# A change to a kernel

A Trainium2 kernel in raw Bass. Each change is traced through the code before it is run; then its result is given, and at the end why.

## The inputs

From the reference program:

~~~python
kernel_name = 'mk_seq_preln_d1_jaxref_r8_e99c20'
~~~

The reference program's inputs, by name, type and shape:

~~~text
L0_attn_hidden_size: float32 [2, 1024, 512]
L0_attn_Wq_c: float32 [192, 512]
L0_attn_bq_c: float32 [192]
L0_attn_Wq_up: float32 [6144, 192]
L0_attn_bq_up: float32 [6144]
L0_attn_Wkv_c: float32 [128, 512]
L0_attn_bkv_c: float32 [128]
L0_attn_Wkv_up: float32 [8192, 64]
L0_attn_bkv_up: float32 [8192]
L0_attn_Wo: float32 [512, 128]
L0_attn_bo: float32 [512]
L0_ffn_k0: bool [512, 512]
L0_ffn_s0: float32 []
L0_ffn_k1: bool [512, 512]
L0_ffn_s1: float32 []
L0_ffn_k2: bool [512, 512]
L0_ffn_s2: float32 []
~~~

## The kernel

This version passes the check below. Parts that the changes do not touch are left out, as marked.

~~~python
from contextlib import ExitStack
from functools import partial
import numpy as np
import concourse.bass as bass
from concourse import mybir
F32 = mybir.dt.float32
F32R = mybir.dt.float32r
F16 = mybir.dt.float16
U8 = mybir.dt.uint8
I32 = mybir.dt.int32
ACT = mybir.ActivationFunctionType
ALU = mybir.AluOpType
AX = mybir.AxisListType
ds = bass.ds
P = 128
NH = 32
NOPE, ROPE, VH = 128, 64, 128
QHEAD = NOPE + ROPE
QL, KVL = 192, 64
QB = QL - P
# ... lines 21 to 25 left out
BLK = 512
NB = TOK // BLK
UN = BLK // P
KEYT = SEQ // P
NG = NB * NH
# ... lines 31 to 35 left out
R_BK = R_WK + KVL
# ... lines 37 to 39 left out
HG = 4
# ... lines 41 to 43 left out
def f32(ap):
    return ap.bitcast(F32)
def prepare(nc, dram, keep):
    with ExitStack() as ctx:
        sb = lambda n, s, d=F32: ctx.enter_context(nc.sbuf_tensor(n, s, d))
        ps = lambda n: ctx.enter_context(nc.psum_tensor(n, [P, 512], F32))
# ... lines 50 to 56 stand in the diff
        x_all = sb("x_all", [P, TT, HID])
        xn, xnH, xnL = keep["x0"], sb("xnH", [P, KT, BLK], F32R), sb("xnL", [P, KT, BLK], F32R)
        cT = xn[0:NH].rearrange("p t d -> p (t d)")
        wl = sb("w_latent", [P, KT, 3 * P])
# ... lines 61 to 64 left out
        wsum, rooted, root, reach = (sb(n, s) for n, s in (("w_squares", [P, 2, 1 + NH // HG]), ("root_of", [P, 4]), ("roots", [P, 4]), ("q_reach", [P, 2])))
        junk = [sb(f"squares{i}", [P, HG, P]) for i in range(2)]
# ... lines 67 to 71 left out
        kvf, qaf, qbf = sb("kvf", [P, BLK]), sb("qaf", [P, BLK]), sb("qbf", [P, BLK])
        psA, psB, psC = ps("psA"), ps("psB"), ps("psC")
        psT = [ps("psT0"), ps("psT1")]
        psN = ps("psN")
        psE, psF = ps("psE"), ps("psF")
# ... lines 77 to 84 stand in the diff
        proj_done, proj_out, latent_low, n_done, n_high, n_out = (
            sem(n) for n in ("proj_done", "proj_out", "latent_low", "n_done", "n_high", "n_out"))
        wabs_ready, bound_done, bound_out, power_out, scale_out, k_scaled = (
            sem(n) for n in ("wabs_ready", "bound_done", "bound_out", "power_out", "scale_out", "k_scaled"))
        qbound_done, q_step, reach_done, term_turned, top_spread, squared, wsum_clear, roots_out, c_ready = (
            sem(n) for n in ("qbound_done", "q_step", "reach_done", "term_turned", "top_spread", "squared", "wsum_clear",
                             "roots_out", "c_ready"))
        wc_high, wc_ready, bsum_done, bsum_out, cT_done, cT_out, c_done = (
            sem(n) for n in ("wc_high", "wc_ready", "bsum_done", "bsum_out", "cT_done", "cT_out", "c_done"))
        groups = NH // HG
        W = 66
        B0 = UN * KVL
        REACH, TERM, TOP = 3, 6, 7
        vA = psE[:, 0:HG * W].rearrange("p (h c) -> p h c", c=W)
        vB = psF[:, 0:HG * W].rearrange("p (h c) -> p h c", c=W)
        ident = keep["ident"]
        block = ctx.enter_context(nc.Block())
        def turns(eng, head, turn):
            head(0)
            with eng.Fori(0, NB - 1) as n:
                turn(n, n + 1)
            turn(NB - 1, None)
        @block.gpsimd
        def _(pool):
            for free in (emptied, proj_out, latent_low, n_out, split_done, xn_used, xnL_ready, xnL_ready, *split_out):
                pool.sem_inc(free, 1)
            nc.gpsimd.memset(ident[:], 0.0).then_inc(const, 1)
            nc.gpsimd.memset(ones[:], 1.0).then_inc(const, 1)
            nc.gpsimd.memset(eps[:], EPS).then_inc(const, 1)
            nc.gpsimd.memset(scales[:], SCALE).then_inc(const, 1)
            nc.gpsimd.memset(ones_all[:], 1.0).then_inc(const, 1)
            pool.sem_inc(squared, 1)
            pool.wait_ge(const, 5)
            nc.gpsimd.affine_select(out=ident[:], in_=ident[:], compare_op=ALU.not_equal, fill=1.0, base=0,
                                    pattern=[[-1, P]], channel_multiplier=1).then_inc(const, 1)
            pool.wait_ge(wlH_ready, 1)
            pool.wait_ge(xn_ready, UN)
            for j in range(3):
                c = slice(j * P, (j + 1) * P)
                nc.gpsimd.tensor_tensor(wlL[:, :, c], wl[:, :, c], f32(wlH[:, :, c]), ALU.subtract).then_inc(wlL_ready, 1)
            def scale_rope(n, i):
                pool.wait_ge(raw_in[i], 16 * n + 16)
                pool.wait_ge(split_done, 2 * n + i + 1)
                nc.gpsimd.tensor_tensor(full[:, :, :, KVL:P], raw[i][:, :, R_QR:R_N].rearrange("p h (s c) -> p h s c", s=2),
                                        scales[:], ALU.mult).then_inc(rope_done, 1)
            def low_latents(n, which):
                tok = ds(n * BLK, BLK)
                for j in which:
                    src, rows, part = ((kvf, P, "kvT"), (qaf, P, "qa"), (qbf, P, "qb"))[j]
                    pool.wait_ge(proj_out, 3 * n + j + 2)
                    high = keep[part + "H"][0:rows, tok]
# ... lines 136 to 143 stand in the diff
                scale_rope(n, 1)
            scale_rope(NB - 1, 0)
            low_latents(NB - 1, (0,))
            scale_rope(NB - 1, 1)
            low_latents(NB - 1, (1, 2))
        @block.sync
        def _(sp):
            def load(g, i):
                sp.dma_start(raw[i][:], dram["raw"][g].rearrange("p (h c) -> p h c", h=HG)).then_inc(raw_in[i], 16)
            def load_x(n):
                sp.wait_ge(x_in, 16 * n)
                sp.dma_start(x_all[:, UN * n:UN * (n + 1), :],
# ... lines 156 to 162 stand in the diff
            sp.dma_start(wl[:], dram["wlT"].rearrange("(k p) c -> p k c", p=P)).then_inc(w_in, 16)
            sp.dma_start(pb[:], dram["pb"]).then_inc(w_in, 16)
            load_x(1)
            load(0, 0)
            load(1, 1)
            sp.dma_start(bqr[P - ROPE:P, :], dram["bqrT"]).then_inc(bias_in, 16)
            load_x(2)
# ... lines 170 to 178 stand in the diff
                store(groups - 2 + i, i)
# ... lines 180 to 186 stand in the diff
            mm = nc.tensor.matmul
            def turned(n, tiles):
                for t in tiles:
                    pe.wait_ge(xnL_ready, UN * n + t + 1)
# ... lines 191 to 194 left out
            def project(n, which):
# ... lines 196 to 198 left out
                for j in which:
                    out, c = (psA, psB, psC)[j], slice(j * P, (j + 1) * P)
# ... lines 201 to 206 left out
            def absorb(n, i):
                pe.wait_ge(raw_in[i], 16 * n + 16)
                pe.wait_ge(emptied, 2 * n + i + 1)
                for h in range(HG):
# ... lines 211 to 213 left out
                last.then_inc(absorbed, 1)
            def head(n):
                pe.wait_ge(const, 6)
# ... lines 217 to 221 left out
            def turn_back(n):
                for u in range(UN):
                    last = nc.tensor.transpose(psN[:, u * KVL:(u + 1) * KVL], kvf[0:KVL, u * P:(u + 1) * P], ident[0:KVL, 0:KVL])
                last.then_inc(n_done, 1)
            def turn(n, nxt):
                if nxt is None:
# ... lines 228 to 238 left out
                else:
                    project(n, range(3))
                    turned(nxt, (0, 1))
# ... lines 242 to 244 left out
                if nxt is not None:
                    turned(nxt, (2, 3))
                turn_back(n)
                if nxt is not None:
                    absorb(n, 1)
            turns(pe, head, turn)
            pe.wait_ge(wc_ready, 1)
            pe.wait_ge(q_step, 1)
            mm(psA[0:NH, 0:1], bqk[:], ones[:], start=True, stop=True).then_inc(bsum_done, 1)
            banks = (psT[0], psT[1], psE, psF)
            for n in range(NB):
                tok, out = slice(n * BLK, (n + 1) * BLK), banks[n][0:NH, :]
# ... lines 257 to 272 left out
            for n in range(NB):
                pe.wait_ge(cT_out, n + 1)
                for t in range(UN * n, UN * (n + 1)):
                    last = nc.tensor.transpose(psA[:, t * NH:(t + 1) * NH], cT[:, t * P:(t + 1) * P], ident[0:NH, 0:NH])
            last.then_inc(c_done, 1)
        @block.scalar
        def _(act):
# ... lines 280 to 287 left out
            def read_absorbed(n, i):
                g = 2 * n + i
                act.wait_ge(absorbed, g + 1)
                act.wait_ge(split_done, g + 1)
                heads = ds(g * HG, HG)
                nc.scalar.activation(full[:, :, 0, 0:KVL], vA[:, :, 0:KVL], ACT.Copy, scale=SCALE)
                nc.scalar.activation(full[0:QB, :, 1, 0:KVL], vB[0:QB, :, 0:KVL], ACT.Copy, scale=SCALE)
                nc.scalar.activation(wcA[:, heads], vA[:, :, KVL], ACT.Copy, scale=SCALE)
                nc.scalar.activation(wcB[0:QB, heads], vB[0:QB, :, KVL], ACT.Copy, scale=SCALE)
                nc.scalar.activation(keep["beff"][0:KVL, heads], vB[QB:P, :, KVL + 1], ACT.Copy,
                                     scale=SCALE).then_inc(emptied, 1)
            def head(n):
                act.wait_ge(const, 5)
                nc.scalar.activation(bsum[:], eps[:], ACT.Sqrt)
                deviation(n)
                act.wait_ge(w_in, 32)
                nc.scalar.activation(wlH[:], wl[:], ACT.Copy).then_inc(wlH_ready, 1)
                nc.scalar.activation(wabs[:, :, 0:P], wl[:, :, 0:P], ACT.Abs).then_inc(wabs_ready, 1)
                nc.scalar.activation(pbabs[:], pb[:], ACT.Abs).then_inc(wabs_ready, 1)
                read_turned(n, range(UN))
                nc.scalar.activation(wabs[:, :, P:3 * P], wl[:, :, P:3 * P], ACT.Square).then_inc(wabs_ready, 1)
                act.wait_ge(wsum_clear, 3)
# ... lines 310 to 318 stand in the diff
                for j in which:
                    out, src, hi = ((kvf, psA, "kvTH"), (qaf, psB, "qaH"), (qbf, psC, "qbH"))[j]
                    act.wait_ge(proj_done, 3 * n + j + 1)
                    if j == 0:
# ... lines 323 to 326 left out
            def turn(n, nxt):
                if nxt is not None:
                    deviation(nxt)
                act.wait_ge(n_out, n + 1)
                act.wait_ge(latent_low, 3 * n + 1)
                if nxt is not None:
                    read_projected(n, range(3))
                    read_turned(nxt, (0, 1))
                    read_absorbed(n, 0)
                    squares(2 * n - 1, 1)
                    read_turned(nxt, (2, 3))
# ... lines 338 to 348 left out
            turns(act, head, turn)
            act.wait_ge(bsum_done, 1)
            nc.scalar.activation(bsum[0:NH, :], psA[0:NH, 0:1], ACT.Copy).then_inc(bsum_out, 1)
# ... lines 352 to 354 left out
            for n, out in enumerate((psT[0], psT[1], psE, psF)):
                act.wait_ge(cT_done, n + 1)
                nc.scalar.activation(cT[:, n * BLK:(n + 1) * BLK], out[0:NH, :], ACT.Identity,
                                     bias=bsum[0:NH, :]).then_inc(cT_out, 1)
        @block.vector
        def _(dve):
            v = nc.vector
            def norm(n):
                rows = lambda t: x_all[:, ds(UN * n + t, 1), :].rearrange("p o d -> p (o d)")
                dve.wait_ge(x_half if isinstance(n, int) else x_in, 16 * n + 16)
                v.memset(spare[:], 0.0)
                for t in range(UN):
                    if t == 2 and isinstance(n, int):
                        dve.wait_ge(x_in, 16)
# ... lines 369 to 377 left out
                for t in range(UN):
                    v.tensor_scalar(xn[:, t, :], rows(t), mv[:, t, 0:1], rstd[:, t:t + 1],
                                    ALU.subtract, ALU.mult).then_inc(xn_ready, 1)
            def low_turned(n, tiles):
                for t in tiles:
                    dve.wait_ge(xnH_ready, UN * n + t + 1)
                    at = (slice(None), slice(None), slice(t * P, (t + 1) * P))
                    v.tensor_tensor(xnL[at], psT[t % 2][:].rearrange("p (k c) -> p k c", k=KT), f32(xnH[at]),
                                    ALU.subtract).then_inc(xnL_ready, 1)
            def split_absorbed(n, i):
                g = 2 * n + i
                heads = ds(g * HG, HG)
                dve.wait_ge(raw_in[i], 16 * n + 16)
                v.scalar_tensor_tensor(out=bqk[:, heads], in0=raw[i][:, :, R_BK], scalar=SCALE,
                                       in1=raw[i][:, :, R_BQ], op0=ALU.mult, op1=ALU.mult)
                dve.wait_ge(rope_done, g + 1)
# ... lines 394 to 407 stand in the diff
                v.scalar_tensor_tensor(out=bound[:, 0:1], in0=psN[:, B0:B0 + 1], scalar=NORM_MAX, in1=pbabs[:, 0:1],
                                       op0=ALU.mult, op1=ALU.add).then_inc(bound_out, 1)
                dve.wait_ge(bound_out, 1)
                v.tensor_scalar(bound[:, 0:1], bound[:, 0:1], TINY, None, ALU.max).then_inc(bound_out, 1)
# ... lines 412 to 416 left out
                v.tensor_scalar(kinv[:], power[:], 2.0 ** -14, None, ALU.mult)
                v.tensor_scalar(keep["inv"][0:KVL, :], power[0:KVL, :], 2.0 ** -14, None, ALU.mult)
                v.tensor_scalar(keep["inv"][KVL:P, :], power[0:KVL, :], 2.0 ** -14, None, ALU.mult)
                dve.wait_ge(scale_out, 1)
                v.tensor_scalar(scale[:], scale[:], 2.0 ** 14, None, ALU.mult).then_inc(scale_out, 1)
                dve.wait_ge(scale_out, 2)
                v.tensor_scalar(kbias[:], pb[:, 0:1], scale[:, 0:1], None, ALU.mult).then_inc(k_scaled, 1)
            def reach_of_queries():
# ... lines 425 to 427 left out
                v.scalar_tensor_tensor(out=bound[:, 1:3], in0=root[:, 0:2], scalar=NORM_MAX, in1=pbabs[:, 1:3],
                                       op0=ALU.mult, op1=ALU.add).then_inc(scale_out, 1)
                dve.wait_ge(scale_out, 3)
                v.tensor_tensor(reach[:, 1:2], root[:, 3:4], bound[:, 2:3], ALU.mult).then_inc(scale_out, 1)
                dve.wait_ge(scale_out, 4)
                v.scalar_tensor_tensor(out=reach[:, 0:1], in0=root[:, 2:3], scalar=bound[:, 1:2], in1=reach[:, 1:2],
                                       op0=ALU.mult, op1=ALU.add).then_inc(q_step, 1)
            def scale_of_queries():
                dve.wait_ge(bias_in, 16)
                v.tensor_scalar(keep["beff"][KVL:P, :], bqr[KVL:P, :], SCALE, None, ALU.mult).then_inc(q_step, 1)
# ... lines 438 to 441 left out
                v.scalar_tensor_tensor(out=term[:], in0=psN[:, B0 + 1:B0 + 2], scalar=btop[:, 0:1], in1=kinv[:],
                                       op0=ALU.add, op1=ALU.mult).then_inc(q_step, 1)
# ... lines 444 to 451 left out
                v.tensor_scalar(keep["unscale"][:], qpower[:], 2.0 ** -14, None, ALU.mult).then_inc(q_step, 1)
# ... lines 453 to 455 left out
                v.tensor_tensor(keep["qscale"][:], qpower[:], kinv[:], ALU.mult).then_inc(q_step, 1)
                dve.wait_ge(q_step, 12)
                v.tensor_scalar(keep["beff"][:], keep["beff"][:], keep["qscale"][:, 0:1], None, ALU.mult)
# ... lines 459 to 462 left out
            def turn(n, nxt):
                if nxt is not None:
                    norm(nxt)
                if nxt is not None:
                    low_turned(nxt, (0, 1))
                split_absorbed(n, 0)
                if nxt is not None:
                    low_turned(nxt, (2, 3))
                split_absorbed(n, 1)
                if nxt is None:
                    dve.wait_ge(qbound_done, 1)
                    v.tensor_copy(rooted[:, 0:2], psT[0][:, 0:2]).then_inc(q_step, 1)
                    dve.wait_ge(emptied, groups + 1)
                    v.tensor_copy(wcAH[:], wcA[:]).then_inc(wc_high, 1)
                    v.tensor_copy(wcBHL[0:QB, :], wcB[0:QB, :]).then_inc(wc_high, 1)
                    dve.wait_ge(wc_high, 2)
                    v.tensor_tensor(wcAL[:], wcA[:], f32(wcAH[:]), ALU.subtract)
                    v.tensor_tensor(wcBHL[QB:P, :], wcB[0:QB, :], f32(wcBHL[0:QB, :]), ALU.subtract).then_inc(wc_ready, 1)
                dve.wait_ge(n_done, n + 1)
                four = psN[:, 0:UN * KVL].rearrange("p (u c) -> p u c", u=UN)
                kvn = keep["kvn"][:, ds(UN * n, UN), :]
                v.tensor_copy(kvn[:, :, 0:KVL], four).then_inc(n_high, 1)
                dve.wait_ge(n_high, n + 1)
                v.tensor_tensor(kvn[:, :, KVL:P], four, kvn[:, :, 0:KVL], ALU.subtract).then_inc(n_out, 1)
            turns(dve, head, turn)
# ... lines 488 to 490 left out
            v.tensor_copy(keep["c_all"][:].rearrange("p (n h u) -> p n u h", n=NB, h=NH),
                          psA[:].rearrange("p (n u h) -> p n u h", n=NB, h=NH)).then_inc(c_ready, 1)
            dve.wait_ge(c_ready, 1)
# ... lines 494 to 505 stand in the diff
        qeL = [sb(f"qeL{i}", [P, BLK], F16) for i in range(3)]
        halves = [sb(f"halves{i}", [P, 2, SEQ], F16) for i in range(UN)]
        PT = [sb(f"PT{i}", [P, 2 * KEYT, BLK], F16) for i in range(2)]
        wvs = sb("wv_scaled", [KVL, VH])
        onorm, onormH, onormL = (keep[n] for n in ("onorm", "onormH", "onormL"))
        row = [sb(f"recip_row{i}", [P, BLK]) for i in range(2)]
        mx, shift, rs, recip = (sb(n, [P, 2 * UN]) for n in ("mx", "shift", "rs", "recip"))
        row1, one2, sized = sb("row1", [P, KT, 2]), sb("one2", [P, 2]), sb("sized", [P, 2])
        bv, ones = sb("bv", [NH, VH]), sb("ones_row", [NH, BLK])
        unit = sb("unit_tile", [P, VH])
# ... lines 516 to 531 stand in the diff
        block = ctx.enter_context(nc.Block())
        def steps(eng, body, after=2):
            for g in range(NG):
                body(g, g // NH, g % NH, g % 2)
            for g in range(NG, NG + after):
# ... lines 537 to 553 stand in the diff
                             transpose=True).then_inc(turned[u], 16)
            def body(g, b, h, par):
                if exists(g):
                    if g >= 2:
# ... lines 558 to 563 stand in the diff
            copied = sem("wv_copied")
            nc.gpsimd.memset(ones[:], 1.0).then_inc(ones_set, 1)
            nc.gpsimd.memset(unit[:], 1.0).then_inc(ones_set, 1)
            pool.wait_ge(ones_set, 2)
            nc.gpsimd.tensor_scalar(unit[:], unit[:], keep["inv"][:], None, ALU.mult).then_inc(ones_set, 1)
            pool.wait_ge(ones_set, 3)
            row, row2 = keep["row"], keep["row2"]
            def rows():
                nc.gpsimd.memset(keep["eps4"][:], EPS)
                nc.gpsimd.memset(row[:], 1.0).then_inc(row_ready, 1)
                pool.wait_ge(row_ready, 1)
                nc.gpsimd.affine_select(out=row[:], in_=row[:], compare_op=ALU.is_ge, fill=INH, base=EXC - 1,
                                        pattern=[[-P, KT]], channel_multiplier=-1).then_inc(row_ready, 1)
                pool.wait_ge(row_ready, 2)
                nc.gpsimd.tensor_scalar(row2[:, :, 0], row[:], 2.0, None, ALU.mult).then_inc(row_ready, 1)
                nc.gpsimd.tensor_scalar(row2[:, :, 1], row[:], -1.0, None, ALU.mult).then_inc(row_ready, 1)
            def signed_rows():
                pool.wait_ge(sign_ready, 2)
                pool.wait_ge(row_ready, 4)
                nc.gpsimd.tensor_scalar(row1[:], row2[:], keep["sign"][:, 1:2], None, ALU.mult).then_inc(row_ready, 1)
                pool.wait_ge(row_ready, 5)
                nc.gpsimd.tensor_scalar(row1[:], row1[:], 2.0 ** -8, None, ALU.mult).then_inc(row_ready, 1)
                nc.gpsimd.tensor_scalar(one2[:, 0:1], keep["sign"][:, 0:1], 2.0, None, ALU.mult).then_inc(row_ready, 1)
                nc.gpsimd.tensor_scalar(one2[:, 1:2], keep["sign"][:, 0:1], -1.0, None, ALU.mult).then_inc(row_ready, 1)
            def weights(j, k):
                pool.wait_ge(row_ready, 8)
                twice, minus = ((one2[:, 0:1], one2[:, 1:2]), (row1[:, k, 0:1], row1[:, k, 1:2]),
                                (row2[:, k, 0:1], row2[:, k, 1:2]))[j]
                nc.gpsimd.tensor_scalar(keep[f"w{j}"][:, k, :], keep["flags"][:, j, k, :], twice, minus, ALU.mult, ALU.add)
            def biased(t):
                nc.gpsimd.tensor_tensor(keep["x0"][:, t, :], keep["x0"][:, t, :], keep["bo"][:], ALU.add).then_inc(bo_added, 1)
            ahead = {20 + t: partial(biased, t) for t in range(UN)} | {28: rows, 36: signed_rows}
            ahead |= {40 + 2 * (KT * j + k): partial(weights, j, k) for j in range(3) for k in range(KT)}
            def split_q(k):
                pool.wait_ge(q_copied, k + 1)
                nc.gpsimd.tensor_copy(qeH[k % 3][:], qef[k % 2][:]).then_inc(q_high, 1)
# ... lines 600 to 611 stand in the diff
                    if g >= 3:
                        pool.wait_ge(wv_done, g - 2)
# ... lines 614 to 632 stand in the diff
                    split_q(g + 2)
                if g in ahead:
                    pool.wait_ge(ffn_in, 16 * 9)
                    ahead[g]()
            steps(pool, body)
        @block.tensor
        def _(pe):
# ... lines 640 to 649 stand in the diff
                mm(O[:], w[:, 0, :], keep["qaL"][:, tok], start=False, stop=False)
                mm(O[:], w[:, 1, :], keep["qaH"][:, tok], start=False, stop=False)
                mm(O[:], w[:, 2, :], keep["qbH"][:, tok], start=False, stop=False)
                mm(O[:], w[:, 2, :], keep["qbL"][:, tok], start=False, stop=True).then_inc(q_filled, 1)
            project_queries(0)
            for _ in range(8):
                mm(S[:, SLOTS - 1, 0:BLK], keep["kvTH"][:, 0:P], keep["kvTH"][:, 0:BLK], start=True, stop=True)
            pe.wait_ge(q_copied, 1)
            project_queries(1)
            def body(g, b, h, par):
                on = exists(g)
                batch = (g - 2) // NH // 2
                def scores(u):
# ... lines 663 to 667 left out
                    q = slice(u * P, (u + 1) * P)
                    for c in range(2):
                        keys = slice((b // 2) * SEQ + c * BLK, (b // 2) * SEQ + (c + 1) * BLK)
                        out = S[:, t % SLOTS, c * BLK:(c + 1) * BLK]
# ... lines 672 to 675 left out
                def values():
# ... lines 677 to 681 left out
                    for kt in range(KEYT):
                        mm(O[:], keep["kvn"][:, batch * KEYT + kt, :], PT[par][:, kt, :], start=(kt == 0), stop=False)
                    for kt in range(KEYT):
                        half = slice(kt % 2 * KVL, (kt % 2 + 1) * KVL)
                        last = mm(O[half, :], keep["kvn"][:, batch * KEYT + kt, 0:KVL], PT[par][:, KEYT + kt, :],
                                  start=False, stop=(kt >= KEYT - 2))
                    last.then_inc(pv_done, 1)
                def output():
                    pe.wait_ge(wv_split, g - 1)
                    pe.wait_ge(onorm_high, g - 1)
                    pe.wait_ge(onorm_low, g - 1)
                    mm(V[:], wvH[par][:], onormH[:], start=False, stop=False)
                    mm(V[:], wvH[par][0:KVL, :], onormL[:], start=False, stop=False)
                    mm(V[:], wvL[par][:], onormH[0:KVL, :], start=False, stop=h == (1 if on else 0)).then_inc(wv_done, 1)
                def project_tile(t):
                    mm(projection[t], keep["vsum"][:, t * P:(t + 1) * P], keep["wo"][:], start=True,
                       stop=True).then_inc(projected0, 1)
# ... lines 699 to 706 left out
                if exists(g - 2) and exists(g - 1):
                    if exists(g + 1):
                        pe.wait_ge(q_copied, g + 2)
                    elif exists(g - 3):
# ... lines 711 to 717 left out
                if exists(g - 2):
# ... lines 719 to 721 left out
                if on:
                    scores(2)
                    scores(3)
                    if h == 2 and b:
                        pe.wait_ge(vsum_out, b)
                        pe.wait_ge(ffn_in, 16 * 9)
                        project_tile(b - 1)
                    if exists(g + 2):
# ... lines 730 to 734 left out
                    if h == 2:
                        if b:
                            pe.wait_ge(summed0, b)
                        else:
                            pe.wait_ge(bv_in, 16)
                            pe.wait_ge(ones_set, 1)
                        mm(V[:], bv[:], ones[:], start=True, stop=False)
                if exists(g - 2) and exists(g - 1):
# ... lines 743 to 745 left out
        def _(act):
            def copy_q(nxt):
                h, i = nxt % NH, nxt % 2
                act.wait_ge(q_filled, nxt + 1)
                if nxt >= 2:
                    act.wait_ge(q_low, nxt - 1)
# ... lines 752 to 756 left out
            def body(g, b, h, par):
                def exp(u):
                    t, col = UN * g + u, par * UN + u
# ... lines 760 to 763 left out
                def high(u):
# ... lines 765 to 769 left out
                def copy_row(out):
# ... lines 771 to 773 left out
                    nc.scalar.activation(row[1 - par][:], out, ACT.Copy).then_inc(row_out, 1)
                if exists(g):
                    for u in range(UN):
                        if u == 3 and exists(g + 2):
# ... lines 778 to 782 left out
                if g == NG:
                    copy_row(S[:, 2, 0:BLK])
                    act.wait_ge(row_ready, 1)
# ... lines 786 to 790 left out
        def _(dve):
            v = nc.vector
            def low(t):
                u = t % UN
                dve.wait_ge(high_out, t + 1)
                v.tensor_tensor(halves[u][:, 1, :], S[:, t % SLOTS, :], halves[u][:, 0, :], ALU.subtract).then_inc(low_out, 1)
            def body(g, b, h, par):
# ... lines 798 to 802 left out
                def shifted(u):
# ... lines 804 to 806 left out
                    v.tensor_scalar(shift[:, col:col + 1], mx[:, col:col + 1], keep["unscale"][:, 0:1],
                                    keep["c_lift"][:, at], ALU.mult, ALU.add).then_inc(shift_ready, 1)
                def add_projection(t):
                    dve.wait_ge(bo_added, t + 1)
                    dve.wait_ge(projected0, t + 1)
                    v.tensor_tensor(keep["x0"][:, t, :], projection[t], keep["x0"][:, t, :], ALU.add).then_inc(summed0, 1)
                def statistics(t):
                    dve.wait_ge(summed0, t + 1)
                    v.bn_stats(keep["st0"][:, t, :], keep["x0"][:, t, :]).then_inc(stats0, 1)
                def signs():
                    sign, sc, factor = keep["sign"], keep["sc"], keep["factor"]
                    dve.wait_ge(ffn_in, 16 * 9)
                    v.tensor_scalar(sign[:], sc[:, 0:2], 0.0, 2.0, ALU.is_ge, ALU.mult).then_inc(sign_ready, 1)
# ... lines 820 to 822 left out
                    v.tensor_tensor(sized[:], sc[:, 0:2], sign[:], ALU.mult).then_inc(sign_ready, 1)
                    dve.wait_ge(sign_ready, 3)
                    v.scalar_tensor_tensor(out=factor[:], in0=sized[:, 0:1], scalar=1024.0, in1=sized[:, 1:2], op0=ALU.mult,
                                           op1=ALU.mult).then_inc(sign_ready, 1)
                    dve.wait_ge(sign_ready, 4)
                    v.tensor_tensor(factor[:], factor[:], sc[:, 2:3], ALU.mult)
                def reciprocals():
# ... lines 830 to 832 left out
                    v.reciprocal(recip[:, (1 - par) * UN:(2 - par) * UN],
                                 rs[:, (1 - par) * UN:(2 - par) * UN]).then_inc(recip_ready, 1)
                def normalized():
                    dve.wait_ge(pv_done, g - 1)
                    dve.wait_ge(row_out, g - 1)
                    if g >= 3:
                        dve.wait_ge(onorm_low, g - 2)
                    v.tensor_tensor(onorm[:], O[:], row[par][:], ALU.mult).then_inc(onorm_ready, 1)
                if on:
                    for u in range(UN):
# ... lines 843 to 854 left out
                        if (u, h) == (1, 2) and b:
                            dve.wait_ge(wv_done, b * NH)
                            v.tensor_copy(keep["vsum"][:, (b - 1) * BLK:b * BLK], V[:]).then_inc(vsum_out, 1)
# ... lines 858 to 879 left out
                if g == NG + 1:
                    normalized()
                    dve.wait_ge(wv_done, NG - 1)
                    v.tensor_copy(keep["vsum"][:, (NB - 1) * BLK:NB * BLK], V[:]).then_inc(vsum_out, 1)
            steps(dve, body)
def feed_forward(nc, dram, keep):
    with ExitStack() as ctx:
        sb = lambda n, s, d=F32: ctx.enter_context(nc.sbuf_tensor(n, s, d))
        ps = lambda n: ctx.enter_context(nc.psum_tensor(n, [P, 512], F32))
        sem = lambda n: ctx.enter_context(nc.semaphore(n))
        x0, wo, bo, eps, factor, vsum, xn2 = (keep[n] for n in ("x0", "wo", "bo", "eps4", "factor", "vsum", "xn2"))
        onorm, onormH, onormL = (keep[n] for n in ("onorm", "onormH", "onormL"))
        wvH, wvL = (keep[n][1] for n in ("wvH", "wvL"))
# ... lines 893 to 900 left out
        x_in = [sem(f"x1_in{n}") for n in range(NB)]
        stored = [sem(f"stored{i}") for i in range(2)]
# ... lines 903 to 905 left out
        (projected, turned, layers_done, last_high, x_bo, summed, stats, std_done, rstd_done, normed, high_in, split_in,
         relu_done, split_h, y_done, last_ready, last_low, last_out, last_added) = (sem(n) for n in names)
# ... lines 908 to 912 left out
        def _(sp):
            for n in range(1, NB):
                sp.dma_start(x1[:, UN * (n - 1):UN * n, :],
                             dram["x"][n * BLK:(n + 1) * BLK, :].rearrange("(t p) d -> p t d", p=P)).then_inc(x_in[n], 16)
            for n in range(NB - 1):
                sp.wait_ge(y_done, UN * n + UN)
                sp.dma_start(dram["out"][n * BLK:(n + 1) * BLK, :].rearrange("(t p) d -> p t d", p=P),
                             y[n % 2][:]).then_inc(stored[n % 2], 16)
            for t in range(UN):
                sp.wait_ge(y_done, UN * (NB - 1) + t + 1)
                sp.dma_start(dram["out"][(UN * (NB - 1) + t) * P:(UN * (NB - 1) + t + 1) * P, :],
                             y[(NB - 1) % 2][:, t, :]).then_inc(stored[1], 16)
            sp.wait_ge(stored[0], 16 * 2)
            sp.wait_ge(stored[1], 16 * (1 + UN))
        @block.gpsimd
        def _(pool):
            nc.gpsimd.tensor_copy(onormH[:], onorm[:]).then_inc(last_high, 1)
            pool.wait_ge(last_high, 1)
            nc.gpsimd.tensor_tensor(onormL[:], onorm[0:KVL, :], f32(onormH[0:KVL, :]), ALU.subtract).then_inc(last_low, 1)
            for n in range(1, NB):
                pool.wait_ge(x_in[n], 16)
                if n > 1:
                    pool.wait_ge(normed, UN * (n - 1))
                for t in range(UN):
                    nc.gpsimd.tensor_tensor(tokens(n, t), tokens(n, t), bo[:], ALU.add).then_inc(x_bo, 1)
        @block.tensor
        def _(pe):
            mm = nc.tensor.matmul
            def last_output():
# ... lines 942 to 944 left out
                mm(C[UN - 1][:], wvH[:], onormH[:], start=True, stop=False)
                mm(C[UN - 1][:], wvH[0:KVL, :], onormL[:], start=False, stop=False)
                mm(C[UN - 1][:], wvL[:], onormH[0:KVL, :], start=False, stop=True).then_inc(last_out, 1)
            def project(n):
                for t in range(UN):
# ... lines 950 to 952 left out
                    tok = slice(n * BLK + t * P, n * BLK + (t + 1) * P)
                    mm(C[t][:], vsum[:, tok], wo[:], start=True, stop=True).then_inc(projected, 1)
# ... lines 955 to 962 left out
            def hidden(n, layer, ready, base):
                for m in range(KT):
                    cols = slice(m * P, (m + 1) * P)
# ... lines 966 to 973 left out
            def output(n):
                for t in range(UN):
                    tok = slice(t * P, (t + 1) * P)
# ... lines 977 to 994 left out
        def _(act):
# ... lines 996 to 998 left out
            def high(n):
# ... lines 1000 to 1008 left out
            high(0)
            for n in range(NB):
# ... lines 1011 to 1014 left out
                if n + 1 < NB:
                    high(n + 1)
        @block.vector
        def _(dve):
            v = nc.vector
            def norm(n):
# ... lines 1021 to 1033 left out
                for t in range(UN):
                    v.tensor_scalar(xn2[:, t, :], tokens(n, t), mv[:, t, 0:1], rstd[:, t:t + 1],
                                    ALU.subtract, ALU.mult).then_inc(normed, 1)
            def low(n):
                for k in range(KT):
                    dve.wait_ge(high_in, KT * n + k + 1)
                    v.tensor_tensor(aL[0][:, k, :], C[k][:], aH[0][:, k, :], ALU.subtract).then_inc(split_in, 1)
            def split(n, layer):
                for m in range(KT):
                    dve.wait_ge(relu_done, 2 * KT * n + layer * KT + m + 1)
                    v.scalar_tensor_tensor(out=aL[layer + 1][:, m, :], in0=L[m][:], scalar=0.0, in1=aH[layer + 1][:, m, :],
                                           op0=ALU.max, op1=ALU.subtract).then_inc(split_h, 1)
            low(0)
            for n in range(NB):
                split(n, 0)
                if n == 0:
                    last = vsum[:, (NB - 1) * BLK:NB * BLK]
# ... lines 1051 to 1054 left out
                split(n, 1)
                if n + 1 < NB:
                    low(n + 1)
                if n > 1:
                    dve.wait_ge(stored[n % 2], 16)
                for t in range(UN):
                    dve.wait_ge(layers_done, 3 * KT * n + 2 * KT + t + 1)
                    v.scalar_tensor_tensor(out=y[n % 2][:, t, :], in0=L[t][:], scalar=factor[:, 0:1], in1=tokens(n, t),
                                           op0=ALU.mult, op1=ALU.add).then_inc(y_done, 1)
def layer(nc, dram):
    with ExitStack() as ctx:
        sb = lambda n, s, d=F32: ctx.enter_context(nc.sbuf_tensor(n, s, d))
        keep = {
            "ident": sb("ident", [P, P]), "vsum": sb("vsum", [P, TOK]), "x0": sb("x0", [P, UN, HID]),
# ... lines 1069 to 1075 stand in the diff
            "kvTH": sb("kvTH", [P, TOK], F16), "kvTL": sb("kvTL", [P, TOK], F16), "kvn": sb("kvn", [P, TT, P], F16),
            "qaH": sb("qaH", [P, TOK], F32R), "qaL": sb("qaL", [P, TOK], F32R),
            "qbH": sb("qbH", [P, TOK], F32R), "qbL": sb("qbL", [P, TOK], F32R),
        }
        prepare(nc, dram, keep)
        keep |= {
            "w0": sb("ffn_w0", [P, KT, HID], F16), "w1": sb("ffn_w1", [P, KT, HID], F16), "w2": sb("ffn_w2", [P, KT, HID], F16),
            "sign": sb("sign", [P, 2]), "factor": sb("factor", [P, 1]), "xn2": sb("xn2", [P, UN, HID]),
            "onorm": sb("onorm", [P, BLK]),
            "onormH": sb("onormH", [P, BLK], F32R), "onormL": sb("onormL", [KVL, BLK], F32R),
            "wvH": [sb(f"wvH{i}", [P, VH], F32R) for i in range(2)],
            "wvL": [sb(f"wvL{i}", [KVL, VH], F32R) for i in range(2)],
        }
        attention(nc, dram, keep)
        feed_forward(nc, dram, keep)
def laid_out(a):
    t = lambda n: np.asarray(a["L0_attn_" + n])
    wq = t("Wq_up").reshape(NH, QHEAD, QL)
    bq = t("bq_up").reshape(NH, QHEAD)
    wkv = t("Wkv_up").reshape(NH, NOPE + VH, KVL)
    bkv = t("bkv_up").reshape(NH, NOPE + VH)
# ... lines 1097 to 1102 left out
    out = {
        "x": t("hidden_size").reshape(TOK, HID),
        "raw": raw.reshape(NH // HG, HG, P, R_N).transpose(0, 2, 1, 3).reshape(NH // HG, P, HG * R_N),
# ... lines 1106 to 1108 left out
        "wv": np.concatenate([wvT, wvT], axis=1), "bv": bkv[:, NOPE:],
        "woT": t("Wo").T, "bo": t("bo"),
# ... lines 1111 to 1115 left out
def kernel(**inputs):
    import concourse.bacc as bacc
    from concourse.bass_utils import run_bass_kernel_spmd
    nc = bacc.Bacc("TRN2", target_bir_lowering=False, num_devices=1)
    arrays = laid_out(inputs)
# ... lines 1121 to 1127 stand in the diff
    return r.results[0]["out"].reshape(BATCH, SEQ, HID)
~~~

## The check

Each version is built for the chip and then run in the instruction-level simulator with its race detector on. The run must end, and the outputs must be finite and agree with the reference within bounds. A version can fail by a data race, a semaphore race, a deadlock, NaN or inf, wrong values, a read of memory that it has not written, or a refusal by the build. The simulator fills memory that was never written with NaN and refuses most reads of bytes that still belong to an earlier tile.

## Change 1, to the kernel above

~~~diff
--- before.py
+++ after.py
@@ -50,7 +50,7 @@
         sem = lambda n: ctx.enter_context(nc.semaphore(n))
         raw = [sb(f"raw{i}", [P, HG, R_N]) for i in range(2)]
         full = sb("w_full", [P, HG, 2, P])
-        split = [sb(f"w_split{i}", [P, HG, 3, P], F32R) for i in range(2)]
+        split = [sb(f"w_split{i}", [P, HG, 2, P]) for i in range(2)]
         wcA, wcB, bqk, bqr = (sb(n, [P, NH]) for n in ("wcA", "wcB", "bqk", "bqr"))
         wcAH, wcAL, wcBHL = (sb(n, [P, NH], F32R) for n in ("wcAH", "wcAL", "wcBHL"))
         scales = sb("scales", [P, HG, 2, ROPE])
@@ -77,8 +77,8 @@
         raw_in = [sem(f"raw_in{i}") for i in range(2)]
         split_out = [sem(f"split_out{i}") for i in range(2)]
         x_half = sem("x_half")
-        bias_in, w_in, x_in, absorbed, emptied, rope_done, half_done, split_done, const = (
-            sem(n) for n in ("bias_in", "w_in", "x_in", "absorbed", "emptied", "rope_done", "half_done", "split_done", "const"))
+        bias_in, w_in, x_in, absorbed, emptied, rope_done, split_done, const = (
+            sem(n) for n in ("bias_in", "w_in", "x_in", "absorbed", "emptied", "rope_done", "split_done", "const"))
         stats, std_done, rstd_done, xn_ready, xn_used, xnH_ready, xnL_ready, wlH_ready, wlL_ready = (
             sem(n) for n in ("stats_p", "std_done", "rstd_done", "xn_ready", "xn_used", "xnH_ready", "xnL_ready",
                              "wlH_ready", "wlL_ready"))
@@ -136,8 +136,8 @@
                     nc.gpsimd.tensor_tensor(keep[part + "L"][0:rows, tok], src[0:rows, :], high if j == 0 else f32(high),
                                             ALU.subtract).then_inc(latent_low, 1)
             nc.gpsimd.memset(wsum[:], 0.0).then_inc(wsum_clear, 1)
-            nc.gpsimd.memset(f32(split[1][:, :, 0, :]), 0.0).then_inc(wsum_clear, 1)
-            nc.gpsimd.memset(f32(split[1][0:QB, :, 2, :]), 0.0).then_inc(wsum_clear, 1)
+            nc.gpsimd.memset(split[1][:, :, 0, :], 0.0).then_inc(wsum_clear, 1)
+            nc.gpsimd.memset(split[1][0:QB, :, 1, :], 0.0).then_inc(wsum_clear, 1)
             with pool.Fori(0, NB - 1) as n:
                 scale_rope(n, 0)
                 low_latents(n, range(3))
@@ -156,7 +156,7 @@
                              dram["x"][n * BLK:(n + 1) * BLK, :].rearrange("(t p) d -> p t d", p=P)).then_inc(x_in, 16)
             def store(g, i):
                 sp.dma_start(dram["weff"][g].rearrange("h p c -> p h c"),
-                             f32(split[i][:].rearrange("p h t c -> p h (t c)"))).then_inc(split_out[i], 16)
+                             split[i][:].rearrange("p h t c -> p h (t c)")).then_inc(split_out[i], 16)
             for half, loaded in enumerate((x_half, x_in)):
                 sp.dma_start(x_all[:, 2 * half:2 * half + 2, :],
                              dram["x"][2 * half * P:2 * (half + 1) * P, :].rearrange("(t p) d -> p t d", p=P)).then_inc(loaded, 16)
@@ -170,9 +170,8 @@
             load_x(3)
             with sp.Fori(0, groups // 2 - 1) as g2:
                 for i in range(2):
-                    sp.wait_ge(half_done, 4 * g2 + 2 * i + 1)
+                    sp.wait_ge(split_done, 2 * g2 + i + 2)
                     load(2 * g2 + i + 2, i)
-                    sp.wait_ge(split_done, 2 * g2 + i + 2)
                     store(2 * g2 + i, i)
             for i in range(2):
                 sp.wait_ge(split_done, groups + i)
@@ -180,7 +179,7 @@
             for i in range(2):
                 sp.wait_ge(split_out[i], 16 * (groups // 2) + 1)
             for i in range(2):
-                sp.dma_start(f32(keep["weff"][i][:].rearrange("p t c -> p (t c)")),
+                sp.dma_start(keep["whole"][i][:].rearrange("p t c -> p (t c)"),
                              dram["weff_h"][i]).then_inc(keep["weff_in"][i], 16)
         @block.tensor
         def _(pe):
@@ -310,9 +309,9 @@
             def squares(g, i):
                 act.wait_ge(split_done, g + 2)
                 act.wait_ge(squared, 2 * g + 3)
-                nc.scalar.activation(junk[0][:], f32(split[i][:, :, 0, :]), ACT.Square,
+                nc.scalar.activation(junk[0][:], split[i][:, :, 0, :], ACT.Square,
                                      accum_out=wsum[:, 0, ds(g + 1, 1)]).then_inc(squared, 1)
-                nc.scalar.activation(junk[1][0:QB], f32(split[i][0:QB, :, 2, :]), ACT.Square,
+                nc.scalar.activation(junk[1][0:QB], split[i][0:QB, :, 1, :], ACT.Square,
                                      accum_out=wsum[0:QB, 1, ds(g + 1, 1)]).then_inc(squared, 1)
             def read_projected(n, which):
                 tok = ds(n * BLK, BLK)
@@ -394,14 +393,9 @@
                 dve.wait_ge(emptied, g + 2)
                 dve.wait_ge(split_out[i], 16 * n + 1)
                 dve.wait_ge(squared, 2 * g + 1)
-                high, low = split[i][:, :, 0, :], split[i][:, :, 1, :]
-                v.tensor_copy(high, full[:, :, 0, :]).then_inc(half_done, 1)
-                v.tensor_copy(split[i][0:QB, :, 2, :], full[0:QB, :, 1, :]).then_inc(half_done, 1)
-                dve.wait_ge(half_done, 2 * g + 1)
-                v.tensor_tensor(low, full[:, :, 0, :], f32(high), ALU.subtract)
-                dve.wait_ge(half_done, 2 * g + 2)
-                v.tensor_tensor(split[i][QB:P, :, 2, :], full[0:QB, :, 1, :], f32(split[i][0:QB, :, 2, :]),
-                                ALU.subtract).then_inc(split_done, 1)
+                v.tensor_copy(split[i][:, :, 0, :], full[:, :, 0, :])
+                v.tensor_copy(split[i][0:QB, :, 1, :], full[0:QB, :, 1, :])
+                v.tensor_copy(split[i][QB:P, :, 1, :], full[0:QB, :, 1, :]).then_inc(split_done, 1)
             def scales_of_latents():
                 dve.wait_ge(bound_done, 1)
                 dve.wait_ge(wabs_ready, 2)
@@ -494,12 +488,14 @@
             v.scalar_tensor_tensor(out=keep["c_lift"][:], in0=keep["c_all"][:], scalar=LIFT, in1=keep["c_all"][:],
                                    op0=ALU.add, op1=ALU.subtract)
 SLOTS = 3
+WP = 4
 def attention(nc, dram, keep):
     with ExitStack() as ctx:
         sb = lambda n, s, d=F32: ctx.enter_context(nc.sbuf_tensor(n, s, d))
         sem = lambda n: ctx.enter_context(nc.semaphore(n))
-        weff, weff_in = keep["weff"], keep["weff_in"]
-        wv = [sb(f"wv{i}", [P, VH]) for i in range(2)]
+        whole, weff_in = keep["whole"], keep["weff_in"]
+        weff = [sb(f"weff{i}", [P, 3, P], F32R) for i in range(2)]
+        wv = sb("wv", [P, NH, VH])
         wvH, wvL = keep["wvH"], keep["wvL"]
         qef = [sb(f"qef{i}", [P, BLK]) for i in range(2)]
         qeH = [sb(f"qeH{i}", [P, BLK], F16) for i in range(3)]
@@ -516,16 +512,16 @@
         S = ctx.enter_context(nc.psum_tensor("S", [P, SLOTS, SEQ], F32))
         O = ctx.enter_context(nc.psum_tensor("O", [P, BLK], F32))
         V = ctx.enter_context(nc.psum_tensor("V", [P, BLK], F32))
-        wv_in = [sem(f"wv_in{i}") for i in range(2)]
+        wv_in = [sem(f"wv_in{i}") for i in range(WP)]
         turned = [sem(f"turned{i}") for i in range(UN)]
         weff_next = [sem(f"weff_next{i}") for i in range(2)]
         names = ("bv_in", "ones_set", "scores_ready", "max_ready", "shift_ready", "probs_ready",
                  "high_out", "low_out", "recip_ready", "row_filled", "pv_done", "onorm_ready", "wv_done", "vsum_out",
-                 "wv_split", "onorm_high", "onorm_low", "ffn_in", "row_ready", "bo_added", "projected0", "summed0",
+                 "wv_split", "weff_high", "weff_split", "onorm_high", "onorm_low", "ffn_in", "row_ready", "bo_added", "projected0", "summed0",
                  "stats0", "std0_done", "rstd0_done", "sign_ready", "q_filled", "q_high", "q_copied", "q_low", "row_out")
         (bv_in, ones_set, scores_ready, max_ready, shift_ready, probs_ready, high_out, low_out,
          recip_ready, row_filled, pv_done, onorm_ready, wv_done, vsum_out,
-         wv_split, onorm_high, onorm_low, ffn_in, row_ready, bo_added, projected0, summed0,
+         wv_split, weff_high, weff_split, onorm_high, onorm_low, ffn_in, row_ready, bo_added, projected0, summed0,
          stats0, std0_done, rstd0_done, sign_ready, q_filled, q_high, q_copied, q_low, row_out) = (sem(n) for n in names)
         ident = keep["ident"]
         projection = [V[:]] * (UN - 1) + [S[:, 0, 0:BLK]]
@@ -537,17 +533,16 @@
                 body(g, NB, g - NG, g % 2)
         def exists(g):
             return 0 <= g < NG
-        def turns(g, par):
-            return g // 2 + 1
         @block.sync
         def _(sp):
-            sp.dma_start(bv[:], dram["bv"]).then_inc(bv_in, 16)
-            sp.dma_start(keep["x0"][:], dram["x"][0:BLK, :].rearrange("(t p) d -> p t d", p=P)).then_inc(ffn_in, 16)
-            sp.dma_start(keep["wo"][:], dram["woT"]).then_inc(ffn_in, 16)
-            sp.dma_start(keep["bo"][:], dram["bo"].partition_broadcast(P)).then_inc(ffn_in, 16)
-            for j in range(3):
+            def load_values(piece):
+                heads = slice(piece * NH // WP, (piece + 1) * NH // WP)
+                sp.dma_start(wv[:, heads, :], dram["wv"][heads].rearrange("h p c -> p h c")).then_inc(wv_in[piece], 16)
+            def load_layer(j):
                 sp.dma_start(keep["flags"][:, j], dram[f"k{j}"].rearrange("(k p) n -> p k n", p=P)).then_inc(ffn_in, 16)
                 sp.dma_start(keep["sc"][:, j:j + 1], dram[f"s{j}"].partition_broadcast(P)).then_inc(ffn_in, 16)
+            sp.dma_start(bv[:], dram["bv"]).then_inc(bv_in, 16)
+            load_values(0)
             def turn(g, u, par):
                 sp.wait_ge(low_out, UN * g + u + 1)
                 sp.dma_start(PT[par][:, :, u * P:(u + 1) * P], halves[u][:].rearrange("p t s -> p (t s)"),
@@ -558,6 +553,16 @@
                         sp.wait_ge(pv_done, g - 1)
                     for u in range(UN):
                         turn(g, u, par)
+                    if g in (1, 3, 5):
+                        load_values((g + 1) // 2)
+                    if g == 7:
+                        sp.dma_start(keep["x0"][:], dram["x"][0:BLK, :].rearrange("(t p) d -> p t d", p=P)).then_inc(ffn_in, 16)
+                    if g == 9:
+                        sp.dma_start(keep["wo"][:], dram["woT"]).then_inc(ffn_in, 16)
+                    if g == 11:
+                        sp.dma_start(keep["bo"][:], dram["bo"].partition_broadcast(P)).then_inc(ffn_in, 16)
+                    if g in (13, 14, 15):
+                        load_layer(g - 13)
             steps(sp, body, after=0)
         @block.gpsimd
         def _(pool):
@@ -600,12 +605,31 @@
                 pool.wait_ge(q_high, k + 1)
                 nc.gpsimd.tensor_tensor(qeL[k % 3][:], qef[k % 2][:], qeH[k % 3][:], ALU.subtract).then_inc(q_low, 1)
             def load_weights(k):
-                pool.wait_ge(q_filled, k - 1)
-                pool.dma_start(f32(weff[k % 2][:].rearrange("p t c -> p (t c)")),
+                pool.dma_start(whole[k % 2][:].rearrange("p t c -> p (t c)"),
                                dram["weff_h"][k % NH]).then_inc(weff_next[k % 2], 16)
+            def split_weights(k):
+                i = k % 2
+                if k < 2:
+                    pool.wait_ge(weff_in[i], 16)
+                else:
+                    pool.wait_ge(weff_next[i], 16 * (k // 2))
+                    pool.wait_ge(q_filled, k - 1)
+                nc.gpsimd.tensor_copy(weff[i][:, 0, :], whole[i][:, 0, :]).then_inc(weff_high, 1)
+                nc.gpsimd.tensor_copy(weff[i][:, 2, :], whole[i][:, 1, :]).then_inc(weff_high, 1)
+                pool.wait_ge(weff_high, 3 * k + 2)
+                nc.gpsimd.tensor_tensor(weff[i][:, 1, :], whole[i][:, 0, :], f32(weff[i][:, 0, :]), ALU.subtract).then_inc(weff_high, 1)
+                pool.wait_ge(weff_high, 3 * k + 3)
+                nc.gpsimd.tensor_tensor(weff[i][QB:P, 2, :], whole[i][QB:P, 1, :], f32(weff[i][QB:P, 2, :]),
+                                        ALU.subtract).then_inc(weff_split, 1)
+                pool.wait_ge(weff_split, k + 1)
+            split_weights(0)
             load_weights(2)
+            split_weights(1)
+            load_weights(3)
             split_q(0)
             split_q(1)
+            split_weights(2)
+            load_weights(4)
             def body(g, b, h, par):
                 if exists(g - 2) and exists(g - 1):
                     pool.wait_ge(onorm_ready, g - 1)
@@ -614,19 +638,18 @@
                     nc.gpsimd.tensor_copy(onormH[:], onorm[:]).then_inc(onorm_high, 1)
                     pool.wait_ge(onorm_high, g - 1)
                     nc.gpsimd.tensor_tensor(onormL[:], onorm[0:KVL, :], f32(onormH[0:KVL, :]), ALU.subtract).then_inc(onorm_low, 1)
-                if exists(g):
-                    if g >= 2:
-                        pool.wait_ge(wv_split, g - 1)
-                    pool.dma_start(wv[par][:], dram["wv"][h]).then_inc(wv_in[par], 16)
                 if exists(g + 3):
-                    load_weights(g + 3)
+                    split_weights(g + 3)
+                if exists(g + 5):
+                    load_weights(g + 5)
                 if exists(g - 1):
                     i = 1 - par
                     if g >= 3:
                         pool.wait_ge(wv_done, g - 2)
-                    pool.wait_ge(wv_in[i], 16 * turns(g - 1, i))
-                    nc.gpsimd.tensor_tensor(wvH[i][:], wv[i][:], unit[:], ALU.mult).then_inc(copied, 1)
-                    nc.gpsimd.tensor_tensor(wvs[:], wv[i][0:KVL, :], unit[0:KVL, :], ALU.mult).then_inc(copied, 1)
+                    of = (g - 1) % NH
+                    pool.wait_ge(wv_in[of * WP // NH], 16)
+                    nc.gpsimd.tensor_tensor(wvH[i][:], wv[:, of, :], unit[:], ALU.mult).then_inc(copied, 1)
+                    nc.gpsimd.tensor_tensor(wvs[:], wv[0:KVL, of, :], unit[0:KVL, :], ALU.mult).then_inc(copied, 1)
                     pool.wait_ge(copied, 2 * g)
                     nc.gpsimd.tensor_tensor(wvL[i][:], wvs[:], f32(wvH[i][0:KVL, :]), ALU.subtract).then_inc(wv_split, 1)
                 if exists(g + 2):
@@ -640,10 +663,7 @@
             mm = nc.tensor.matmul
             def project_queries(nxt):
                 b, i = nxt // NH, nxt % 2
-                if nxt < 2:
-                    pe.wait_ge(weff_in[i], 16)
-                else:
-                    pe.wait_ge(weff_next[i], 16 * (nxt // 2))
+                pe.wait_ge(weff_split, nxt + 1)
                 tok = slice(b * BLK, (b + 1) * BLK)
                 w = weff[i]
                 mm(O[:], w[:, 0, :], keep["qaH"][:, tok], start=True, stop=False)
@@ -1069,7 +1089,7 @@
             "wo": sb("wo", [P, HID]), "bo": sb("bo", [P, HID]), "flags": sb("flags", [P, 3, KT, HID], U8),
             "sc": sb("sc", [P, 3]), "row": sb("row", [P, KT]), "row2": sb("row2", [P, KT, 2]), "eps4": sb("eps4", [P, 1]),
             "st0": sb("st0", [P, UN, 6]), "mv0": sb("mv0", [P, UN, 2]), "std0": sb("std0", [P, UN]), "rstd0": sb("rstd0", [P, UN]),
-            "weff": [sb(f"weff{i}", [P, 3, P], F32R) for i in range(2)],
+            "whole": [sb(f"weff_whole{i}", [P, 2, P]) for i in range(2)],
             "weff_in": [ctx.enter_context(nc.semaphore(f"weff_in{i}")) for i in range(2)],
             "beff": sb("beff", [P, NH]), "c_all": sb("c_all", [P, NG * UN]), "c_lift": sb("c_lift", [P, NG * UN]),
             "inv": sb("kv_inv", [P, 1]), "qscale": sb("q_scale", [P, 1]), "unscale": sb("unscale", [P, 1]),
@@ -1121,7 +1141,7 @@
     dram = {n: nc.dram_tensor("in_" + n, v.shape, mybir.dt.from_np(v.dtype), kind="ExternalInput").ap()
             for n, v in arrays.items()}
     dram["out"] = nc.dram_tensor("out", (TOK, HID), F32, kind="ExternalOutput").ap()
-    dram["weff"] = nc.dram_tensor("weff_scratch", (NH // HG, HG, P, 3 * P), F32, kind="Internal").ap()
+    dram["weff"] = nc.dram_tensor("weff_scratch", (NH // HG, HG, P, 2 * P), F32, kind="Internal").ap()
     dram["weff_h"] = dram["weff"].rearrange("g h p c -> (g h) p c")
     layer(nc, dram)
     r = run_bass_kernel_spmd(nc, [{"in_" + n: v for n, v in arrays.items()}], core_ids=[0])
~~~

### Trace

**Step 1. Hunks in order.**
- `split` goes from `[P, HG, 3, P]` F32R to `[P, HG, 2, P]` F32, two copies.
- Semaphore `half_done` is removed.
- The Pool memsets clear `split[1]` planes 0 and 1 instead of 0 and 2.
- `store` drops the bitcast. The sync loop waits `split_done` before both the load and the store.
- The preload targets `keep["whole"]`.
- `squares` reads planes 0 and 1.
- `split_absorbed` becomes three copies with one increment.
- Attention gets its own `weff` in F32R, a whole `wv` of `[P, NH, VH]`, four `wv_in`, `weff_high` and `weff_split`; `turns` is removed.
- Sync loads values in four pieces and spreads the x0, wo, bo and layer loads over g = 7..15.
- Pool gains `split_weights`. `load_weights` loses its wait and runs further ahead. The per-head `wv` DMA goes, with its `wv_split` wait.
- PE waits `weff_split`.
- `keep["whole"]` is `[P, 2, P]` twice, and the scratch row is 2*P.

**Step 2. Does the raw reload still wait for every reader?**
`split_done` starts at 1, so after group g it is g+2. `sp.wait_ge(split_done, 2 * g2 + i + 2)` is therefore the end of group g = 2*g2+i. The split of g waited `rope_done, g + 1` (Pool's raw read) and `emptied, g + 2` (ACT after PE's `absorbed`). The `bqk` instruction precedes on the same Vector queue, which is strict FIFO. At g=0 the wait is 2, and at g=5 it is 7. The last two stores wait 8 and 9. All raw readers are covered, later than `half_done` allowed.

**Step 3. The three copies.**
They write `split[i]` plane 0, then rows 0:64 and rows 64:128 of plane 1, from `full`. None reads another's output, so no wait was lost with `half_done`. Each has one SBUF input, so none of them can be the first instruction of the two-input quadrant hazard. The single increment is on the last of a FIFO engine, as with the old `low` write. Reuse is held by `split_out[i], 16 * n + 1` and `squared, 2 * g + 1`. `squares(-1, 1)` reads exactly what the memsets clear, after `wsum_clear, 3`. Every byte of the stored [P, 4, 256] is written.

**Step 4. DRAM and preload shapes.**
`weff[g]` is [4, 128, 256], and `p h (t c)` gives [128, 4, 256]. `whole[i]` flattens to [128, 256], like `weff_h[i]`. The preload follows both `split_out` waits of 65 (four stores of 16 plus 1).

Could Pool's `load_weights(2)` read DRAM early? `split_weights(0)` first waits `weff_in[0], 16`. That DMA was issued only after both 65 waits, which orders the read.

**Step 5. `split_weights` by hand.**
k=0: the copies raise `weff_high` to 2, the wait is 2, the subtract makes 3, the wait is 3, and the last subtract makes `weff_split` 1. k=2: `weff_next[0]` 16, `q_filled` 1, then highs 8 and 9. k=127: `weff_next[1]` 16*63 = 1008; loads 3, 5, ..., 127 are 63 DMAs. The counts agree.

The fourth instruction works in place on rows 64:128 of plane 2, whose copy is covered by the `3k+2` wait. Contents: plane 0 is high, plane 1 is low, plane 2 is high above and low below. That is the old layout.

**Step 6. Reuse of `whole` and `weff`.**
`load_weights(4)` writes `whole[0]` after `split_weights(2)` ended with `pool.wait_ge(weff_split, 3)`. In body g, split g+3 precedes load g+5, the same parity. At g=122 the last load is 127. Each `weff_next` has one DMA in flight.

`weff[k % 2]` is overwritten after `q_filled, k - 1`, the end of projection k-2. PE's `weff_split, nxt + 1` covers all four writes, since Pool itself waited for the earlier three.

**Step 7. Can the new waits form a cycle?**
Prologue: split 0 frees projection 0, ACT copies it, split 1 frees projection 1, and `split_q(0)` and `split_q(1)` follow. Split 2 needs `weff_next[0]` 16 and `q_filled` 1. Body g's split g+3 needs `q_filled` g+2, which the removed `load_weights` wait also required at that place. No new dependency turns back.

**Step 8. The removed `wv_split` wait.**
It also covered `wvs`: body g rewrites `wvs`, which body g-1's `wvL` subtract reads. Is that still ordered? The remaining `wv_done, g - 2` reaches only the previous subtract. However, body g-1 next runs `split_q(g+1)`, whose `pool.wait_ge(q_high, ...)` follows a later Pool instruction. Both accesses use partitions 0:64.

Pool cores do not form a barrier across partitions, but each core runs its own share in order, and these partitions belong to the same cores. For g=127 and 128 there is no `split_q` in between, yet `onorm_high, g - 1` is waited after a later Pool copy. So an intermediate completion stands between them on every trip.

**Step 9. Value pieces.**
Pieces 0..3 cover heads 0:8 to 24:32, issued at the start and at g=1, 3, 5. Head 8 is used at g=9 with `wv_in[1], 16`. `of` for g=128 is 31, index 3. The pieces never overwrite one another, so one wait of 16 serves all blocks.

**Step 10. Delayed `ffn_in` loads.**
x0, wo, bo and six layer DMAs make nine, matching 16*9. The last is issued at g=15. Pool's first consumer is g=20, and PE's is g=34. Vector's `signs()` waits on the same total; its call is in left-out lines. Were it before g=16, it could block `low_out` and hang. The printed Pool consumer of its result is at 36. Whether the left-out lines name `turns` is likewise not printed.

**Step 11. Space.**
`wv` adds 15 KiB and `weff` 3 KiB, and `whole` saves 1 KiB in `keep`. With SEQ=1024 and HID=512 the initial `keep` is about 78.7 kB, the later `keep` about 28.7 kB and attention about 86.7 kB. That is 194 kB against about 208 KiB, so it fits by some 18 kB. Prepare shrinks.

**Step 12. Operand legality.**
Pool touches only SBUF, and its F32R outputs have the form already used for `onormH` and `wvL`. PE reads `weff` written as F32R.

**Step 13. Weighing.**
No printed line gives a fault. The riskiest new access is the DMA into `whole[k % 2]` behind Pool's reads, closed by `pool.wait_ge(weff_split, k + 1)`. Next is the `wvs` rewrite, closed by the `q_high` and `onorm_high` waits. The remaining doubt is the unseen place of `signs()`. The forecast is a pass.

Verdict before the run: it passes the check (chance of passing: 81 in 100).

### Result

The version passed the check. It also gave the right result on a Trainium2 chip.

## Why change 1 passed

A near version failed with a data race:

~~~text
RaceCondition: Serialization hazard (Pool instruction with Q7 core 4 reading SBUF partitions 64-79 then Pool instruction with Q7 core 0 reading SBUF partitions 64-79): the earlier instruction is Pool instruction #43 and engine Pool is only synchronized with Pool instructions through #42 when the current instruction issues; two Q7 cores both reading, or both writing, the same 16 SBUF partitions at the same time can corrupt data and hang the Pool engine (seen on trn2 hardware). Make the Pool engine wait for the earlier instruction's completion before it issues the current one.
Earlier instruction:
[cut]
~~~

From that version to this one:

~~~diff
--- before.py
+++ after.py
@@ -606,5 +606,4 @@
                 nc.gpsimd.tensor_tensor(qeL[k % 3][:], qef[k % 2][:], qeH[k % 3][:], ALU.subtract).then_inc(q_low, 1)
             def load_weights(k):
-                pool.wait_ge(weff_split, k - 1)
                 pool.dma_start(whole[k % 2][:].rearrange("p t c -> p (t c)"),
                                dram["weff_h"][k % NH]).then_inc(weff_next[k % 2], 16)
@@ -618,9 +617,10 @@
                 nc.gpsimd.tensor_copy(weff[i][:, 0, :], whole[i][:, 0, :]).then_inc(weff_high, 1)
                 nc.gpsimd.tensor_copy(weff[i][:, 2, :], whole[i][:, 1, :]).then_inc(weff_high, 1)
-                pool.wait_ge(weff_high, 2 * k + 1)
-                nc.gpsimd.tensor_tensor(weff[i][:, 1, :], whole[i][:, 0, :], f32(weff[i][:, 0, :]), ALU.subtract)
-                pool.wait_ge(weff_high, 2 * k + 2)
+                pool.wait_ge(weff_high, 3 * k + 2)
+                nc.gpsimd.tensor_tensor(weff[i][:, 1, :], whole[i][:, 0, :], f32(weff[i][:, 0, :]), ALU.subtract).then_inc(weff_high, 1)
+                pool.wait_ge(weff_high, 3 * k + 3)
                 nc.gpsimd.tensor_tensor(weff[i][QB:P, 2, :], whole[i][QB:P, 1, :], f32(weff[i][QB:P, 2, :]),
                                         ALU.subtract).then_inc(weff_split, 1)
+                pool.wait_ge(weff_split, k + 1)
             split_weights(0)
             load_weights(2)
~~~

The riskiest place is the fourth instruction of `split_weights`, on `[QB:P, 2, :]`, with QB = 64. Pool cores are counted from the operand's start partition, so its core 0 reads partitions 64-79. In the plane-1 subtract before it, which starts at 0, core 4 reads those same partitions. Here the plane-1 subtract carries `.then_inc(weff_high, 1)`, and `pool.wait_ge(weff_high, 3 * k + 3)` counts it: two copies plus one subtract per k.

The near version left that subtract without an increment. Its wait, `2 * k + 2`, was met by the two copies alone. The message fits: Pool was synchronized through #42, likely the second copy, while #43, likely the subtract, was still open.

`pool.wait_ge(weff_split, k + 1)` guards the other side, between the fourth instruction and the next Pool work that starts at partition 0. In the near version `load_weights` waited for the same count where a load followed. At g = 123 and 124 `exists(g + 5)` is false, so no such wait stood after those splits; a failure there was not run.

The trace in hindsight. The forecast was right, but the real risk was never named. Step 5 decided it by count: it follows the `3k+3` wait between the third and fourth instructions, yet gives only the reason that the plane 2 copy is covered by `3k+2`. It never says that the shift of start to partition 64 needs the wait. Step 6 uses the end of `split_weights`, where Pool waits for `weff_split`, only for the DMA into `whole` (its other use of `weff_split` is PE's wait), and step 13 ranks that DMA and `wvs` as the top risks.

The recounts hold, among them 63 loads and 1008, and about 194 kB of SBUF.

Step 10 rested on left-out lines for the place of `signs()` and for any other use of `turns`; the pass settles both doubts.

To carry over. When a Pool sequence gains an instruction whose operand starts at another partition than its neighbours', and the two both read, or both write, some of the same 16 partitions, check that a wait or an explicit drain covers the completion of the instruction just before it and of the shifted one before the next; a wait that counts only earlier copies then leaves two cores on the same 16 partitions.
